# A change to a kernel

A Trainium2 kernel in raw Bass for eight cores. Each change is traced through the code before it is run; then its result is given, and at the end why.

## The inputs

The reference program's inputs, by name, type and shape, before any split over the cores:

~~~text
L0_attn_x: float32 [4, 4096, 1024]
L0_attn_wq: float32 [1024, 1024]
L0_attn_wk: float32 [256, 1024]
L0_attn_wv: float32 [256, 1024]
L0_attn_wo: float32 [1024, 1024]
L0_attn_q_norm_w: float32 [64]
L0_attn_k_norm_w: float32 [64]
L0_ffn_W_r: float32 [1024, 1024]
L0_ffn_W_k: float32 [1024, 1024]
L0_ffn_W_v: float32 [1024, 1024]
L0_ffn_mu_r: float32 [1024]
L0_ffn_mu_k: float32 [1024]
~~~

## The kernel

This version passes the check below. Parts that the changes do not touch are left out, as marked.

~~~python
import numpy as np
import concourse.bass as bass
import concourse.mybir as mybir
from concourse.bass_utils import run_bass_kernel_spmd
F32 = mybir.dt.float32
AF = mybir.ActivationFunctionType
ALU = mybir.AluOpType
AX = mybir.AxisListType
D = 1024
NCH = 8
NH = 16
B, L = 4, 4096
CORE_T = 2048
HALO = 16
TILE = 512
NT = CORE_T // TILE
KW = TILE + HALO
VW = TILE + 32
QB = 32
KB = 48
NPAIR = TILE // (2 * QB)
PAIR0 = [QB * (4 * (p // 2) + p % 2) for p in range(NPAIR)]
NEG = -1e30
NB = 11
SEG = 7
SLOTS = NB * SEG
NRING = 10
J_KV, J_Q, J_K, J_R, J_V, J_O = 0, 1, 3, 5, 7, 9
FIRST = {"xn": 0, "xk": 21, "xr": 35, "ka": 49, "o": 63}
TIDX = {"xn": 0, "xk": 1, "xr": 2, "ka": 3, "o": 4}
SEG_RAW = {0: 0, 2: 1, 5: 3}
SEG_S = {1: 2, 3: 3, 4: 1, 6: 4}
S_SEG = {1: 4, 2: 1, 3: 3, 4: 6}
def seg_at(t, k):
    return k if t > 0 or k not in (1, 2) else 3 - k
def seg_done(o):
    return 3 if o in (1, 2) else o + 1
def _mask(first):
    sl = np.array([2.0 ** (-0.5 * (h + 1)) for h in range(NH)], dtype=np.float64)
    m = np.full((4, QB, 2, 2, 2, KB), NEG, dtype=np.float64)
    for g in range(4):
        for par in range(2):
            for b in range(2):
                for i in range(QB):
                    for sub in range(2):
                        for j in range(i, i + 17):
                            if first and sub == 0 and j < 16:
                                continue
                            m[g, i, par, b, sub, j] = sl[4 * g + 2 * b + par] * (j - i - 16)
    return m.astype(np.float32).reshape(128, 8 * KB)
# ... lines 51 to 55 left out
    blk = np.zeros((128, 128), dtype=np.float32)
# ... lines 57 to 65 left out
def build_program():
    nc = bass.Bass("TRN2", target_bir_lowering=False)
    inp = lambda name, shape: nc.dram_tensor(name, shape, F32, kind="ExternalInput").ap()
    xin = inp("xin", [D, HALO + CORE_T])
    yout = nc.dram_tensor("yout", [D, CORE_T], F32, kind="ExternalOutput").ap()
    w_raw = inp("w_raw", [NB * 4 * 128, 1024])
    w_sum = nc.dram_tensor("w_sum", [NB * 4 * 128, 1024], F32, kind="Internal").ap()
# ... lines 73 to 83 left out
    sb = lambda name, shape: nc.alloc_sbuf_tensor(name, shape, F32).ap()
    pm = lambda name, shape: nc.alloc_psum_tensor(name, shape, F32).ap()
    xbuf = sb("xbuf", [128, NCH * TILE])
    xnbuf = sb("xnbuf", [128, NCH * (TILE + 1)])
    xrbuf = sb("xrbuf", [128, NCH * TILE])
    xkbuf = sb("xkbuf", [128, NCH * TILE])
    qbuf = sb("qbuf", [128, NCH * TILE])
# ... lines 91 to 99 left out
    aux = sb("aux", [128, 1024])
# ... lines 101 to 109 left out
    blk = sb("blk", [128, 128])
# ... lines 111 to 118 left out
    htmp = sb("htmp", [128, HALO])
    khsq = sb("khsq", [128, 2 * HALO])
    psA = pm("psA", [128, 512])
    psB = pm("psB", [128, 512])
    psC = pm("psC", [128, 512])
    psX = pm("psX", [128, 1024])
    psY = pm("psY", [128, 512])
    psZ = pm("psZ", [128, 1024])
    EPS_LN = scal[:, 0:1]
    EPS_RM = scal[:, 1:2]
    chunks = lambda b, w: b.rearrange("p (c t) -> p c t", t=w)
    X3 = chunks(xbuf, TILE)
    XNB = chunks(xnbuf, TILE + 1)
    XN = XNB[:, :, 1:TILE + 1]
    XP = XNB[:, :, 0:TILE]
    KA = XN
    XR3 = chunks(xrbuf, TILE)
    XK3 = chunks(xkbuf, TILE)
    Q4 = qbuf.rearrange("p (b u k v q) -> p b u k v q", b=2, u=2, v=2, q=QB)
    QS = chunks(qbuf, 2 * TILE)
    R3 = chunks(rbuf, TILE)
    K3 = chunks(kbuf, KW)
    VT3 = chunks(vtbuf, VW)
# ... lines 142 to 144 left out
    XH3 = chunks(xhbuf, HALO)
# ... lines 146 to 149 left out
    SRC = {"xn": XN, "xk": XK3, "xr": XR3, "ka": KA}
    BCAST = [psX[:, 0:512], psX[:, 512:1024], psY[:, 0:512], psZ[:, 512:1024]]
    stat = pbuf[0][:, 0:512]
    rows = pbuf[0][:, 0:512]
    def source(j):
        return "xn" if j < J_K else "xk" if j < J_R else "xr" if j < J_V else "ka" if j < J_O else "o"
    def out_view(j, m, n):
        if j == J_KV:
            return (K3, VT3)[m][:, :, HALO + 256 * n: HALO + 256 * n + 256]
        if j < J_K:
            return Q4[:, :, m, 8 * n:8 * n + 8, j - J_Q, :]
        buf = KA if j < J_R else R3
        c = 4 * m + 2 * ((j - 1) % 2)
        return buf[:, c:c + 2, 256 * n: 256 * n + 256]
    def q_chunk(c):
        return Q4[:, c % 2, c // 4, :, c // 2 % 2, :]
    by_block = lambda v: v.rearrange("p (k q) -> p k q", q=QB)
    by_block2 = lambda v: v.rearrange("p c (k q) -> p c k q", q=QB)
    opnd = lambda o: ring[:, 1024 * (o % NRING): 1024 * (o % NRING) + 1024]
# ... lines 169 to 171 left out
    w_count = lambda o: 16 * sum(1 for i in range(o % NRING, o + 1, NRING) if not is_sum0(i))
    st_count = lambda o: 16 * sum(1 for i in range(o % NRING, o + 1, NRING) if is_sum0(i))
    def c11_scalar(t, j):
        return 7 * t + min(j + 1, 7)
    sem = lambda name: nc.semaphore(name).__enter__()
    with nc.Block() as block:
        d_const, d_mask, d_xh, d_y = sem("d_const"), sem("d_mask"), sem("d_xh"), sem("d_y")
# ... lines 179 to 181 left out
        d_aux = sem("d_aux")
        d_w = [sem("d_w%d" % i) for i in range(NRING)]
        d_st = [sem("d_st%d" % i) for i in range(NRING)]
        t_seg, t_stat, t_halo, t_kvh, t_khms = sem("t_seg"), sem("t_stat"), sem("t_halo"), sem("t_kvh"), sem("t_khms")
        t_vtr, t_krms, t_qrms, t_rb = sem("t_vtr"), sem("t_krms"), sem("t_qrms"), sem("t_rb")
        t_qk, t_tr, t_pv = sem("t_qk"), sem("t_tr"), sem("t_pv")
        v_init, v_sum, v_fold, v_var, v_rstd, v_xm, v_xn = (sem("v_init"), sem("v_sum"), sem("v_fold"), sem("v_var"),
                                                           sem("v_rstd"), sem("v_xm"), sem("v_xn"))
        v_hvar, v_xh, v_kh = sem("v_hvar"), sem("v_xh"), sem("v_kh")
        v_xk, v_xr = sem("v_xk"), sem("v_xr")
        v_t = [sem("v_t%d" % (i + 1)) for i in range(4)]
        v_u2, v_c22a, v_c22, v_c21, v_c12, v_c11 = (sem("v_u2"), sem("v_c22a"), sem("v_c22"), sem("v_c21"),
                                                    sem("v_c12"), sem("v_c11"))
# ... lines 195 to 198 left out
        s_kvh, s_khsq, s_khstd = sem("s_kvh"), sem("s_khsq"), sem("s_khstd")
        s_s1, s_c11, s_ka, s_sig = sem("s_s1"), sem("s_c11"), sem("s_ka"), sem("s_sig")
# ... lines 201 to 203 left out
        def sync_program(SY):
# ... lines 205 to 208 left out
            def load(o):
                t, j, s = o // SLOTS, (o % SLOTS) // SEG, o % SEG
                if is_sum0(o):
                    return
                p = o - NRING
                if p >= 0:
                    SY.wait_ge(t_seg, seg_done(p))
                    if p < SLOTS:
                        if p % SEG == 0:
                            SY.wait_ge(v_sum, 4 * (p // SEG) + 3)
                        elif p % SEG in (1, 2):
                            SY.wait_ge(v_sum, 4 * (p // SEG) + 4)
                        if is_sum0(p):
                            SY.wait_ge(d_st[p % NRING], st_count(p))
                if s in SEG_RAW:
                    src = raw_dram(j, SEG_RAW[s])
                else:
                    src = sum_dram(j, SEG_S[s])
                    first = SEG * j + s
                    SY.wait_ge(d_st[first % NRING], st_count(first))
                SY.dma_start(out=opnd(o), in_=src).then_inc(d_w[o % NRING], 16)
            def load_aux(j):
                if j > 0:
                    SY.wait_ge(v_sum, 4 * (j - 1) + 3)
                    SY.wait_ge(t_kvh, 2)
                SY.dma_start(out=aux[:, :], in_=raw_dram(j, 2)).then_inc(d_aux, 16)
            def store_sum(j, i):
                o = SEG * j + S_SEG[i]
                SY.wait_ge(v_sum, 4 * j + i)
                SY.dma_start(out=sum_dram(j, i), in_=opnd(o)).then_inc(d_st[o % NRING], 16)
            def store_y(t, j, m, n):
                c = 4 * m + 2 * (j - J_O)
                if (m, n) == (0, 0):
                    SY.wait_ge(v_c11, 4 * t + j - J_V + 1)
                else:
                    SY.wait_ge(g_stage, 3 * (4 * t + j - J_V) + {(1, 1): 1, (1, 0): 2, (0, 1): 3}[m, n])
                SY.dma_start(out=yout3[:, c:c + 2, TILE * t + 256 * n:TILE * t + 256 * n + 256],
                             in_=R3[:, c:c + 2, 256 * n:256 * n + 256]).then_inc(d_y, 16)
# ... lines 247 to 298 left out
        def tensor_program(T):
            def ln_stat(t):
                T.wait_ge(v_fold, 2 * t + 3)
                T.matmul(psX[:, 0:512], onesd[:, :], XK3[:, 4, :], start=True, stop=True)
                T.wait_ge(v_fold, 2 * t + 4)
                T.matmul(psX[:, 512:1024], onesd[:, :], XK3[:, 0, :], start=True, stop=True).then_inc(t_stat, 1)
            def moving(name, u, n):
                if name == "o":
                    return [Q4[:, c % 2, u, 8 * n:8 * n + 8, c // 2, :] for c in range(4)]
                return [SRC[name][:, 4 * u + c, 256 * n:256 * n + 256] for c in range(4)]
            def segment(t, k):
                j, s = k // SEG, k % SEG
                o, bi = SLOTS * t + k, NB * t + j
                name = source(j)
                ti = 5 * t + TIDX[name]
                if is_sum0(o):
                    T.wait_ge(v_sum, 4 * j + SEG_S[s])
                else:
                    T.wait_ge(d_w[o % NRING], w_count(o))
                if s == 0:
                    bank, mov = A3, moving(name, 0, 0)
                    if name == "xn" and j == J_KV:
                        T.wait_ge(v_xn, 2 * t + 4 if t else 1)
                    elif j == J_K:
                        T.wait_ge(v_xk, 8 * t + 8)
                    elif j == J_R:
                        T.wait_ge(v_xr, 8 * t + 8)
                    elif j == J_V:
                        T.wait_ge(s_ka, 8 * t + 8)
                    elif j == J_O:
                        T.wait_ge(s_o, NPAIR * t + NPAIR)
                    if bi > 0:
                        if 1 <= j <= J_V:
                            T.wait_ge(s_c11, c11_scalar(t, j - 1))
                        else:
                            T.wait_ge(v_c11, 4 * t + max(j - J_V, 0))
                elif s == 1:
                    bank, mov = C3, [T3D[1][:, ch, :] for ch in range(4)]
                    T.wait_ge(v_t[1], ti + 1)
                    T.wait_ge(v_c21, bi)
                elif s == 2:
                    bank, mov = A3, moving(name, 1, 0)
                    T.wait_ge(s_s1, bi + 1)
                    if o == 2:
                        T.wait_ge(v_xn, 2)
                elif s == 3:
                    bank, mov = C3, [T3D[2][:, ch, :] for ch in range(4)]
                    T.wait_ge(v_t[2], ti + 1)
                    T.wait_ge(v_u2, bi + 1)
                elif s == 4:
                    bank, mov = B3, [T3D[0][:, ch, :] for ch in range(4)]
                    T.wait_ge(v_t[0], ti + 1)
                    T.wait_ge(v_c12, bi)
                elif s == 5:
                    bank, mov = C3, [T3D[3][:, ch, :] for ch in range(4)]
                    T.wait_ge(v_t[3], ti + 1)
                    T.wait_ge(v_c22a, bi + 1)
                else:
                    bank, mov = B3, moving(name, 1, 1)
                    T.wait_ge(v_c22, bi + 1)
                w = opnd(o)
                for ch in range(4):
                    for co in range(2):
                        out = by_block(bank[:, co, :]) if name == "o" and s in SEG_RAW else bank[:, co, :]
                        mm = T.matmul(out, w[:, 256 * ch + 128 * co: 256 * ch + 128 * co + 128], mov[ch], start=(s in (0, 1, 4) and ch == 0 and co == 0),
                                      stop=(ch == 3), skip_group_check=True)
                mm.then_inc(t_seg, 1)
            def qk(t, p):
                if p == 0:
# ... lines 368 to 381 left out
            def transposes(t, p):
                T.wait_ge(v_norm, NPAIR * t + p + 1)
                T.wait_ge(s_pt, NPAIR * t + p)
                for kv in range(4):
                    tr = T.transpose(psY[:, 128 * kv:128 * kv + 128], pbuf[p % 2][:, 128 * kv:128 * kv + 128],
                                     ident[:, :])
                tr.then_inc(t_tr, 1)
            def pv(t, p):
                T.wait_ge(s_pt, NPAIR * t + p + 1)
                T.wait_ge(s_o, NPAIR * t + p)
                for b in range(2):
                    for sub in range(2):
                        for par in range(2):
                            out = psZ[64 * par:64 * par + 64, 512 * sub + 128 * b:512 * sub + 128 * b + 128]
                            vc = 256 * p + 128 * b + 64 * par
                            mm = T.matmul(out, vbuf[64 * sub:64 * sub + KB, vc:vc + 64],
                                          ptbuf[64 * sub:64 * sub + KB, 256 * par + 128 * b:256 * par + 128 * b + 128],
                                          start=True, stop=True, tile_position=(64 * sub, 64 * par))
                mm.then_inc(t_pv, 1)
            def rms_rows(ci, a, group, first, last):
                return T.matmul(psZ[32 * group:32 * group + 32, 0:512], sel[:, 32 * a:32 * a + 32], R3[:, ci, :],
                                start=first, stop=last, tile_position=(0, 32 * group), skip_group_check=True)
            def rms_bcast(group, a, out):
                return T.matmul(out, selT[32 * group:32 * group + 32, 128 * a:128 * a + 128],
                                rows[32 * group:32 * group + 32, :], start=True, stop=True,
                                tile_position=(32 * group, 0))
            def kv_halo(m):
                for co in range(2):
                    for ci in range(NCH):
                        w = (opnd(0) if ci < 4 else opnd(2)) if m == 0 else (aux if ci < 4 else opnd(5))
                        cc = 256 * (ci % 4) + 128 * co
                        mm = T.matmul(psZ[:, HALO * (2 * m + co):HALO * (2 * m + co) + HALO], w[:, cc:cc + 128],
                                      XH3[:, ci, :], start=(ci == 0), stop=(ci == NCH - 1))
                mm.then_inc(t_kvh, 1)
            T.wait_ge(v_init, 1)
            T.wait_ge(d_xh, 16)
            T.wait_ge(s_hsq, 1)
            for ci in range(NCH):
                T.matmul(psY[:, 0:HALO], onesd[:, :], XH3[:, ci, :], start=(ci == 0), stop=(ci == NCH - 1))
            for ci in range(NCH):
                mm = T.matmul(psY[:, HALO:2 * HALO], onesd[:, :], XHSQ3[:, ci, :], start=(ci == 0), stop=(ci == NCH - 1))
            mm.then_inc(t_halo, 1)
            for h, (mean, msq) in enumerate(((psX[:, 0:256], psX[:, 512:768]), (psB[:, 0:256], psC[:, 0:256]))):
                if h == 1:
                    T.wait_ge(v_xh, 1)
                    T.wait_ge(d_w[0], w_count(0))
                    T.wait_ge(d_w[2], w_count(2))
                    kv_halo(0)
                T.wait_ge(v_fold, 2 * h + 1)
                T.matmul(mean, onesd[:, :], XK3[:, 4, 256 * h:256 * h + 256], start=True, stop=True)
                T.wait_ge(v_fold, 2 * h + 2)
                T.matmul(msq, onesd[:, :], XK3[:, 0, 256 * h:256 * h + 256], start=True, stop=True).then_inc(t_stat, 1)
            for t in range(NT):
                for k in range(SLOTS):
                    if t == 0 and k == 2:
                        T.wait_ge(d_aux, 16)
                        T.wait_ge(d_w[5], w_count(5))
                        kv_halo(1)
                    if t == 0 and k == 3:
                        T.wait_ge(d_const, 16 * 8)
                        T.wait_ge(s_khsq, 1)
                        T.matmul(psZ[:, 64:96], blk[:, :], khsq[:, :], start=True, stop=True).then_inc(t_khms, 1)
                    if k == 9:
                        T.wait_ge(v_c21, NB * t + 1)
                        T.wait_ge(v_c12, NB * t + 1)
                        if t == 0:
                            T.wait_ge(s_kvh, 2)
                        else:
                            T.wait_ge(v_hcopy, t)
                        T.wait_ge(v_xm, 2 * t + 4)
                        for p in range(NPAIR):
                            for b in range(2):
# ... lines 454 to 478 left out
                    if k == 26:
# ... lines 480 to 482 left out
                        rms_bcast(2, 1, psY[:, 0:512])
                        rms_bcast(3, 1, psZ[:, 512:1024]).then_inc(t_rb, 1)
                    if k == 27:
                        T.wait_ge(v_app, 10 * t + 8)
                        rms_bcast(0, 1, psX[:, 0:512])
                        rms_bcast(1, 1, psX[:, 512:1024]).then_inc(t_rb, 1)
                    if 29 <= k <= 50 and (k - 29) % 3 == 0:
                        qk(t, (k - 29) // 3)
# ... lines 491 to 494 left out
                    if k == 55 and t + 1 < NT:
                        T.wait_ge(v_sub, NPAIR * (t + 1))
                        ln_stat(t + 1)
                    segment(t, seg_at(t, k))
        def vector_program(V):
            def make_sum(j, i):
                o = SEG * j + S_SEG[i]
                p = o - NRING
                if p >= 0:
                    V.wait_ge(t_seg, seg_done(p))
                    if is_sum0(p):
                        V.wait_ge(d_st[p % NRING], st_count(p))
                a11, a12, a22 = SEG * j, SEG * j + 2, SEG * j + 5
                s1, s2 = SEG * j + S_SEG[1], SEG * j + S_SEG[2]
                if i == 1:
                    V.wait_ge(d_aux, 16 * (j + 1))
                    V.wait_ge(d_w[a22 % NRING], w_count(a22))
                    op = V.tensor_tensor(opnd(o), aux[:, :], opnd(a22), op=ALU.add)
                elif i == 2:
                    V.wait_ge(d_w[a11 % NRING], w_count(a11))
                    op = V.tensor_tensor(opnd(o), opnd(s1), opnd(a11), op=ALU.subtract)
                elif i == 3:
                    op = V.tensor_tensor(opnd(o), opnd(a11), aux[:, :], op=ALU.subtract)
                else:
                    V.wait_ge(d_w[a12 % NRING], w_count(a12))
                    op = V.tensor_tensor(opnd(o), opnd(a12), opnd(s2), op=ALU.subtract)
                op.then_inc(v_sum, 1)
            def ln_fold(t, part):
                XKV = xkbuf.rearrange("p (s c t) -> p s c t", s=2, t=TILE)
                if part == 0:
                    V.wait_ge(s_sq, 2 * t + 8)
                    V.tensor_tensor(XK3[:, 0:4, :], XK3[:, 0:4, :], XK3[:, 4:8, :], op=ALU.add)
                elif part == 1:
                    V.tensor_tensor(XK3[:, 4:8, :], X3[:, 0:4, :], X3[:, 4:8, :], op=ALU.add)
                elif part == 2:
                    V.tensor_tensor(XKV[:, :, 0:2, :], XKV[:, :, 0:2, :], XKV[:, :, 2:4, :], op=ALU.add)
                else:
                    V.tensor_tensor(XKV[:, :, 0, :], XKV[:, :, 0, :], XKV[:, :, 1, :], op=ALU.add).then_inc(v_fold, 2)
            def ln_var(t):
                V.wait_ge(s_m2, t + 2)
                V.tensor_tensor(stat, psX[:, 512:1024], stat, op=ALU.subtract).then_inc(v_var, 1)
            def ln_rstd(t):
                V.wait_ge(s_std, t + 2)
                V.reciprocal(stat, stat)
            def ln_center(t, half):
                x = X3[:, 4 * half:4 * half + 4, :]
                V.wait_ge(s_m2, t + 2)
                V.tensor_tensor(x, x, psX[:, 0:512].unsqueeze(1).broadcast_to([128, 4, 512]),
                                op=ALU.subtract).then_inc(v_xm, 1)
            def ln_scale(t, half):
                V.tensor_tensor(XN[:, 4 * half:4 * half + 4, :], X3[:, 4 * half:4 * half + 4, :],
                                stat.unsqueeze(1).broadcast_to([128, 4, 512]), op=ALU.mult).then_inc(v_xn, 1)
            def shift_diff(half):
                c = slice(4 * half, 4 * half + 4)
                V.tensor_tensor(XR3[:, c, :], XN[:, c, :], XP[:, c, :], op=ALU.subtract)
            def mix(dst, mu, c, done):
                V.scalar_tensor_tensor(dst[:, c, :], XR3[:, c, :], mu[:, c:c + 1], XP[:, c, :],
                                       op0=ALU.mult, op1=ALU.add).then_inc(done, 1)
            def make_t_o(t, i):
                V.wait_ge(t_seg, SLOTS * t + FIRST["o"] - (2, 5, 3, 1)[i])
                V.wait_ge(s_o, NPAIR * t + NPAIR)
                for b in range(2):
                    o = lambda u, n: Q4[:, b, u, 8 * n:8 * n + 8, :, :]
                    T = [tbuf[x].rearrange("p (v b k q) -> p b k v q", v=2, b=2, q=QB)[:, b] for x in range(4)]
# ... lines 559 to 567 left out
            def make_t(t, name, i):
                if name == "o":
                    make_t_o(t, i)
                    return
                src = SRC[name]
                f = FIRST[name]
                if t > 0 or name != "xn":
                    V.wait_ge(t_seg, SLOTS * t + f - (2, 5, 3, 1)[i])
                if i == 0:
                    if name == "ka":
                        V.wait_ge(s_ka, 8 * t + 8)
                    op = V.tensor_tensor(T3D[0], src[:, 0:4, 256:512], src[:, 0:4, 0:256], op=ALU.subtract)
                elif i == 1:
                    op = V.tensor_tensor(T3D[1], src[:, 4:8, 256:512], T3D[0], op=ALU.subtract)
                elif i == 2:
                    op = V.tensor_tensor(T3D[2], src[:, 4:8, 256:512], src[:, 0:4, 256:512], op=ALU.subtract)
                else:
                    op = V.tensor_tensor(T3D[3], src[:, 4:8, 0:256], T3D[1], op=ALU.subtract)
                op.then_inc(v_t[i], 1)
            def evacuate(t, k):
                j, s = k // SEG, k % SEG
                shaped = by_block2 if J_Q <= j < J_K else lambda v: v
                bi = NB * t + j
                staged = j >= J_V
                after = 3 * (4 * t + max(j - J_V, 0) - 1) if (j == 0 and t > 0) or j > J_V else None
                if s in (0, 2) and not (s == 2 and staged):
                    return
                V.wait_ge(t_seg, seg_done(SEG * bi + s))
                if s == 1:
                    V.wait_ge(s_s1, bi + 1)
                    if after is not None:
                        V.wait_ge(g_stage, after + 3)
                    V.tensor_tensor(U2V, S1V, C3, op=ALU.add).then_inc(v_u2, 1)
                elif s == 2:
                    dst = out_view(j, 0, 0)
                    if j < J_O:
                        V.wait_ge(s_sig, 6 * t + 6)
                        V.tensor_tensor(dst, A3, dst, op=ALU.mult).then_inc(v_c11, 1)
                    else:
                        V.wait_ge(g_x, 8 * t + 4 * (j - J_O) + 1)
                        V.tensor_tensor(dst, A3, dst, op=ALU.add).then_inc(v_c11, 1)
                elif s == 3:
                    if after is not None:
                        V.wait_ge(g_stage, after + 1)
                    V.tensor_tensor(C22V, S1V, C3, op=ALU.add).then_inc(v_c22a, 1)
                elif s == 4:
                    V.tensor_tensor(C22V if staged else out_view(j, 1, 1), shaped(C22V), shaped(B3),
                                    op=ALU.add).then_inc(v_c22, 1)
                elif s == 5:
                    V.tensor_tensor(S1V if staged else out_view(j, 1, 0), shaped(S1V), shaped(C3),
                                    op=ALU.add).then_inc(v_c21, 1)
                else:
                    V.tensor_tensor(U2V if staged else out_view(j, 0, 1), shaped(U2V), shaped(B3),
                                    op=ALU.add).then_inc(v_c12, 1)
# ... lines 622 to 636 left out
            def softmax_b(t, p):
                P3 = pbuf[p % 2].rearrange("p (s k) -> p s k", k=64)[:, :, 0:KB]
                V.wait_ge(s_exp, NPAIR * t + p + 1)
                V.tensor_reduce(psum_l[:, 0:8], P3, axis=AX.X, op=ALU.add)
                V.drain()
                V.reciprocal(psum_l[:, 8:16], psum_l[:, 0:8])
                V.drain()
                V.tensor_tensor(P3, P3, psum_l[:, 8:16].unsqueeze(-1).broadcast_to([128, 8, KB]),
                                op=ALU.mult).then_inc(v_norm, 1)
# ... lines 646 to 650 left out
            MEAN, MSQ = (psX[:, 0:256], psB[:, 0:256]), (psX[:, 512:768], psC[:, 0:256])
            def add_quarter(h, i):
                tk = slice(256 * h, 256 * h + 256)
                V.wait_ge(d_x0[4 * h + i], 16)
                if i == 1:
                    V.wait_ge(d_x0[4 * h], 16)
                V.tensor_tensor(AX2[:, :, tk], X3[:, 0:2, tk] if i == 1 else AX2[:, :, tk],
                                X3[:, 2 * i:2 * i + 2, tk], op=ALU.add)
                V.wait_ge(s_sq, 4 * h + i + 1)
                V.tensor_tensor(AS2[:, :, tk], XK3[:, 0:2, tk] if i == 1 else AS2[:, :, tk],
                                XK3[:, 2 * i:2 * i + 2, tk], op=ALU.add)
                V.drain()
            def fold_half(h):
                tk = slice(256 * h, 256 * h + 256)
                V.tensor_tensor(XK3[:, 4, tk], AX2[:, 0, tk], AX2[:, 1, tk], op=ALU.add).then_inc(v_fold, 1)
                V.tensor_tensor(XK3[:, 0, tk], AS2[:, 0, tk], AS2[:, 1, tk], op=ALU.add).then_inc(v_fold, 1)
            def var_half(h):
                st = stat[:, 256 * h:256 * h + 256]
                V.wait_ge(s_m2, h + 1)
                V.tensor_tensor(st, MSQ[h], st, op=ALU.subtract).then_inc(v_var, 1)
            def center_piece(h, c):
                x = X3[:, c:c + 4, 256 * h:256 * h + 256]
                V.tensor_tensor(x, x, MEAN[h].unsqueeze(1).broadcast_to([128, 4, 256]),
                                op=ALU.subtract).then_inc(v_xm, 1)
            def rstd_half(h):
                st = stat[:, 256 * h:256 * h + 256]
                V.wait_ge(s_std, h + 1)
                V.reciprocal(st, st)
                V.drain()
            def scale_piece(h, c):
                tk = slice(256 * h, 256 * h + 256)
                V.tensor_tensor(XN[:, c:c + 4, tk], X3[:, c:c + 4, tk],
                                stat[:, tk].unsqueeze(1).broadcast_to([128, 4, 256]), op=ALU.mult).then_inc(v_xn, 1)
            for i in range(1, 4):
                add_quarter(0, i)
            fold_half(0)
            V.wait_ge(s_hm2, 1)
            V.tensor_tensor(htmp[:, :], psY[:, HALO:2 * HALO], htmp[:, :], op=ALU.subtract).then_inc(v_hvar, 1)
            V.tensor_tensor(XH3, XH3, psY[:, 0:HALO].unsqueeze(1).broadcast_to([128, NCH, HALO]), op=ALU.subtract)
            add_quarter(1, 1)
            V.wait_ge(s_hstd, 1)
            V.reciprocal(htmp[:, :], htmp[:, :])
            V.drain()
            V.tensor_tensor(XH3, XH3, htmp[:, :].unsqueeze(1).broadcast_to([128, NCH, HALO]),
                            op=ALU.mult).then_inc(v_xh, 1)
            V.drain()
            V.tensor_copy(XNB[:, :, 0], XH3[:, :, HALO - 1])
            var_half(0)
            center_piece(0, 0)
            add_quarter(1, 2)
            rstd_half(0)
            scale_piece(0, 0)
            center_piece(0, 4)
            add_quarter(1, 3)
            fold_half(1)
            scale_piece(0, 4)
            make_sum(0, 1)
            V.drain()
            make_sum(0, 2)
            var_half(1)
            center_piece(1, 0)
            center_piece(1, 4)
            rstd_half(1)
            scale_piece(1, 0)
            scale_piece(1, 4)
            V.drain()
            make_t(0, "xn", 0)
            V.drain()
            make_t(0, "xn", 1)
            for t in range(NT):
                for k in range(SLOTS):
                    V.drain()
                    if k > 0:
                        evacuate(t, seg_at(t, k - 1))
                    elif t > 0:
                        evacuate(t - 1, SLOTS - 1)
                    if t == 0:
# ... lines 728 to 746 left out
                    if t == 0 and k == 4:
# ... lines 748 to 751 left out
                        V.scalar_tensor_tensor(K3[:, :, 0:HALO], K3[:, :, 0:HALO], knw[:, 0:1], KHSQ3,
                                               op0=ALU.mult, op1=ALU.mult).then_inc(v_kh, 1)
                    if t == 0:
                        if k in (2, 3):
# ... lines 756 to 760 left out
                    elif 1 <= k < 9:
                        mix(XR3, mur, k - 1, v_xr)
                    if k == 20:
                        V.tensor_copy(XNB[:, :, 0], XNB[:, :, TILE])
                    if k == 24:
                        V.wait_ge(s_rrows, t + 1)
                        V.reciprocal(rows, rows).then_inc(v_rrows, 1)
                    if k == 25:
                        V.wait_ge(t_rb, 3 * t + 1)
                        for c in range(2):
                            V.scalar_tensor_tensor(K3[:, c, HALO:KW], K3[:, c, HALO:KW], knw[:, 0:1],
                                                   psX[:, 512 * c:512 * c + 512], op0=ALU.mult,
                                                   op1=ALU.mult).then_inc(v_app, 1)
                        for c in range(2):
                            V.scalar_tensor_tensor(q_chunk(4 + c), q_chunk(4 + c), qnw[:, 0:1],
                                                   by_block(BCAST[2 + c]), op0=ALU.mult,
                                                   op1=ALU.mult).then_inc(v_app, 1)
                    if k == 26:
                        V.wait_ge(t_rb, 3 * t + 2)
# ... lines 780 to 793 left out
                    if t + 1 < NT:
# ... lines 795 to 803 left out
                        if k in (65, 66):
                            if k == 65:
                                V.wait_ge(t_seg, SLOTS * t + 63)
                            ln_scale(t + 1, k - 65)
                        if k in (67, 68):
# ... lines 809 to 814 left out
        def scalar_program(S):
            def evacuate(t, k):
                j, s = k // SEG, k % SEG
                bi = NB * t + j
                if s == 0:
                    S.wait_ge(t_seg, seg_done(SEG * bi))
                    if bi > 0:
                        if j == 0 or j > J_V:
                            S.wait_ge(g_stage, 3 * (4 * t + max(j - J_V, 0) - 1) + 2)
                        else:
                            S.wait_ge(v_c21, bi)
                    S.copy(s1buf[:, :], psA[:, :]).then_inc(s_s1, 1)
                elif s == 2 and j < J_V:
                    S.wait_ge(t_seg, seg_done(SEG * bi + 2))
                    dst = out_view(j, 0, 0)
                    if j < J_K:
                        S.copy(dst, A3 if j == J_KV else by_block2(A3)).then_inc(s_c11, 1)
                    elif j < J_R:
                        S.activation(dst, A3, AF.Relu).then_inc(s_c11, 1)
                        S.drain()
                        S.activation(dst, dst, AF.Square).then_inc(s_ka, 1)
                    else:
                        S.activation(dst, A3, AF.Sigmoid).then_inc(s_c11, 1)
                elif s in (4, 5, 6) and J_K <= j < J_V:
                    done, m, n = {4: (v_c22, 1, 1), 5: (v_c21, 1, 0), 6: (v_c12, 0, 1)}[s]
                    dst = out_view(j, m, n)
                    S.wait_ge(done, bi + 1)
                    if j < J_R:
                        S.activation(dst, dst, AF.Relu)
                        S.drain()
                        S.activation(dst, dst, AF.Square).then_inc(s_ka, 1)
                    else:
                        S.activation(dst, dst, AF.Sigmoid).then_inc(s_sig, 1)
            def ln_square(t, half):
                c = slice(4 * half, 4 * half + 4)
                S.wait_ge(d_x[half], 16 * t)
                S.activation(XK3[:, c, :], X3[:, c, :], AF.Square).then_inc(s_sq, 1)
            def ln_m2(t):
                S.wait_ge(t_stat, t + 2)
                S.activation(stat, psX[:, 0:512], AF.Square).then_inc(s_m2, 1)
            def ln_std(t):
                S.wait_ge(v_var, t + 2)
                S.activation(stat, stat, AF.Sqrt, bias=EPS_LN).then_inc(s_std, 1)
            S.dma_start(out=XH3, in_=xin3[:, :, 0:HALO]).then_inc(d_xh, 16)
            S.dma_start(out=scal[:, :], in_=c_scal[:, :]).then_inc(d_scal, 16)
            def square_quarter(h, i):
                tk = slice(256 * h, 256 * h + 256)
                S.wait_ge(d_x0[4 * h + i], 16)
                S.activation(XK3[:, 2 * i:2 * i + 2, tk], X3[:, 2 * i:2 * i + 2, tk], AF.Square).then_inc(s_sq, 1)
            def m2_half(h, mean):
                S.wait_ge(t_stat, h + 1)
                S.activation(stat[:, 256 * h:256 * h + 256], mean, AF.Square).then_inc(s_m2, 1)
            def std_half(h):
                st = stat[:, 256 * h:256 * h + 256]
                S.wait_ge(v_var, h + 1)
                S.activation(st, st, AF.Sqrt, bias=EPS_LN).then_inc(s_std, 1)
# ... lines 871 to 877 left out
            square_quarter(1, 1)
            S.wait_ge(v_hvar, 1)
            S.wait_ge(d_scal, 16)
            S.activation(htmp[:, :], htmp[:, :], AF.Sqrt, bias=EPS_LN).then_inc(s_hstd, 1)
            m2_half(0, psX[:, 0:256])
            square_quarter(1, 2)
# ... lines 884 to 887 left out
            for t in range(NT):
                for k in range(SLOTS):
                    if k > 0:
                        evacuate(t, seg_at(t, k - 1))
                    if t == 0 and k == 2:
                        S.wait_ge(t_kvh, 2)
                        S.copy(K3[:, :, 0:HALO], psZ[:, 0:32].rearrange("p (c t) -> p c t", t=HALO)).then_inc(s_kvh, 1)
                        S.copy(VT3[:, :, 0:HALO],
                               psZ[:, 32:64].rearrange("p (c t) -> p c t", t=HALO)).then_inc(s_kvh, 1)
                        S.drain()
                        S.activation(KHSQ3, K3[:, :, 0:HALO], AF.Square).then_inc(s_khsq, 1)
                    if t == 0 and k == 3:
                        S.wait_ge(t_khms, 1)
                        S.activation(khsq[:, :], psZ[:, 64:96], AF.Sqrt, bias=EPS_RM).then_inc(s_khstd, 1)
                    if k == 9:
                        S.wait_ge(v_c12, NB * t + 1)
                        S.wait_ge(d_y, 16 * 8 * t)
                        S.drain()
                        S.activation(R3[:, 6:8, :], K3[:, :, HALO:KW], AF.Square).then_inc(s_ksq, 1)
                        S.wait_ge(t_vtr, t + 1)
                        S.copy(vbuf[:, 0:1024], psX[:, :])
                        S.copy(vbuf[:, 1024:2048], psZ[:, :]).then_inc(s_v, 1)
                    if k in (15, 21):
                        S.drain()
                    if k == 15:
                        S.wait_ge(v_c12, NB * t + 2)
                        S.activation(by_block2(R3[:, 0:2, :]), Q4[:, :, 0, :, 0, :], AF.Square).then_inc(s_qsq, 1)
                        S.activation(by_block2(R3[:, 4:6, :]), Q4[:, :, 1, :, 0, :], AF.Square).then_inc(s_qsq, 1)
                    if k == 21:
                        S.wait_ge(t_krms, t + 1)
                        S.wait_ge(v_c21, NB * t + 3)
                        S.activation(by_block2(R3[:, 6:8, :]), Q4[:, :, 1, :, 1, :], AF.Square).then_inc(s_qsq, 1)
                        S.wait_ge(v_c12, NB * t + 3)
# ... lines 921 to 979 left out
_NC_CACHE = [None]
def _operands(wt, cols):
    out = []
    for m in range(2):
        for kh in range(2):
            w = wt[512 * kh:512 * kh + 512, cols[m]:cols[m] + 256]
            out.append(w.reshape(4, 128, 256).transpose(1, 0, 2).reshape(128, 1024))
    return out
def kernel(L0_attn_x, L0_attn_wq, L0_attn_wk, L0_attn_wv, L0_attn_wo,
# ... lines 989 to 999 left out
    qnw = f32c(np.tile(np.asarray(L0_attn_q_norm_w), 2)[:, None])
    knw = f32c(np.tile(np.asarray(L0_attn_k_norm_w), 2)[:, None])
    mur = f32c(np.asarray(L0_ffn_mu_r).reshape(NCH, 128).T)
    muk = f32c(np.asarray(L0_ffn_mu_k).reshape(NCH, 128).T)
    scal = f32c(np.tile(np.array([1e-5, 0.01], dtype=np.float32), (128, 1)))
# ... lines 1005 to 1031 left out
~~~

## The check

Each version is built for the chip and then run in the instruction-level simulator with its race detector on. The run must end, and the outputs must be finite and agree with the reference within bounds. A version can fail by a data race, a semaphore race, a deadlock, NaN or inf, wrong values, a read of memory that it has not written, or a refusal by the build. The simulator fills memory that was never written with NaN and refuses most reads of bytes that still belong to an earlier tile.

## Change 1, to the kernel above

~~~diff
--- before.py
+++ after.py
@@ -29,12 +29,13 @@
 FIRST = {"xn": 0, "xk": 21, "xr": 35, "ka": 49, "o": 63}
 TIDX = {"xn": 0, "xk": 1, "xr": 2, "ka": 3, "o": 4}
 SEG_RAW = {0: 0, 2: 1, 5: 3}
+SEG_OF = {0: 0, 1: 2, 3: 5}
 SEG_S = {1: 2, 3: 3, 4: 1, 6: 4}
 S_SEG = {1: 4, 2: 1, 3: 3, 4: 6}
-def seg_at(t, k):
-    return k if t > 0 or k not in (1, 2) else 3 - k
+DIRECT = [(0, 0), (2, 0), (1, 1), (3, 1), (2, 0), (0, 0), (3, 1), (1, 1)]
+HW = HALO + TILE // 2
 def seg_done(o):
-    return 3 if o in (1, 2) else o + 1
+    return {0: 5, 2: 7, 5: 6}.get(o, 0) if o < SEG else o + 1
 def _mask(first):
     sl = np.array([2.0 ** (-0.5 * (h + 1)) for h in range(NH)], dtype=np.float64)
     m = np.full((4, QB, 2, 2, 2, KB), NEG, dtype=np.float64)
@@ -84,7 +85,7 @@
     sb = lambda name, shape: nc.alloc_sbuf_tensor(name, shape, F32).ap()
     pm = lambda name, shape: nc.alloc_psum_tensor(name, shape, F32).ap()
     xbuf = sb("xbuf", [128, NCH * TILE])
-    xnbuf = sb("xnbuf", [128, NCH * (TILE + 1)])
+    xnbuf = sb("xnbuf", [128, NCH * KW])
     xrbuf = sb("xrbuf", [128, NCH * TILE])
     xkbuf = sb("xkbuf", [128, NCH * TILE])
     qbuf = sb("qbuf", [128, NCH * TILE])
@@ -128,9 +129,9 @@
     EPS_RM = scal[:, 1:2]
     chunks = lambda b, w: b.rearrange("p (c t) -> p c t", t=w)
     X3 = chunks(xbuf, TILE)
-    XNB = chunks(xnbuf, TILE + 1)
-    XN = XNB[:, :, 1:TILE + 1]
-    XP = XNB[:, :, 0:TILE]
+    XNB = chunks(xnbuf, KW)
+    XN = XNB[:, :, HALO:KW]
+    XP = XNB[:, :, HALO - 1:KW - 1]
     KA = XN
     XR3 = chunks(xrbuf, TILE)
     XK3 = chunks(xkbuf, TILE)
@@ -182,12 +183,12 @@
         d_aux = sem("d_aux")
         d_w = [sem("d_w%d" % i) for i in range(NRING)]
         d_st = [sem("d_st%d" % i) for i in range(NRING)]
-        t_seg, t_stat, t_halo, t_kvh, t_khms = sem("t_seg"), sem("t_stat"), sem("t_halo"), sem("t_kvh"), sem("t_khms")
+        t_seg, t_stat, t_halo, t_khms = sem("t_seg"), sem("t_stat"), sem("t_halo"), sem("t_khms")
         t_vtr, t_krms, t_qrms, t_rb = sem("t_vtr"), sem("t_krms"), sem("t_qrms"), sem("t_rb")
         t_qk, t_tr, t_pv = sem("t_qk"), sem("t_tr"), sem("t_pv")
         v_init, v_sum, v_fold, v_var, v_rstd, v_xm, v_xn = (sem("v_init"), sem("v_sum"), sem("v_fold"), sem("v_var"),
                                                            sem("v_rstd"), sem("v_xm"), sem("v_xn"))
-        v_hvar, v_xh, v_kh = sem("v_hvar"), sem("v_xh"), sem("v_kh")
+        v_hvar, v_kh = sem("v_hvar"), sem("v_kh")
         v_xk, v_xr = sem("v_xk"), sem("v_xr")
         v_t = [sem("v_t%d" % (i + 1)) for i in range(4)]
         v_u2, v_c22a, v_c22, v_c21, v_c12, v_c11 = (sem("v_u2"), sem("v_c22a"), sem("v_c22"), sem("v_c21"),
@@ -212,7 +213,8 @@
                     return
                 p = o - NRING
                 if p >= 0:
-                    SY.wait_ge(t_seg, seg_done(p))
+                    if seg_done(p) > 0:
+                        SY.wait_ge(t_seg, seg_done(p))
                     if p < SLOTS:
                         if p % SEG == 0:
                             SY.wait_ge(v_sum, 4 * (p // SEG) + 3)
@@ -230,7 +232,7 @@
             def load_aux(j):
                 if j > 0:
                     SY.wait_ge(v_sum, 4 * (j - 1) + 3)
-                    SY.wait_ge(t_kvh, 2)
+                    SY.wait_ge(t_seg, 4)
                 SY.dma_start(out=aux[:, :], in_=raw_dram(j, 2)).then_inc(d_aux, 16)
             def store_sum(j, i):
                 o = SEG * j + S_SEG[i]
@@ -318,7 +320,7 @@
                 if s == 0:
                     bank, mov = A3, moving(name, 0, 0)
                     if name == "xn" and j == J_KV:
-                        T.wait_ge(v_xn, 2 * t + 4 if t else 1)
+                        T.wait_ge(v_xn, 2 * t + 4)
                     elif j == J_K:
                         T.wait_ge(v_xk, 8 * t + 8)
                     elif j == J_R:
@@ -338,13 +340,11 @@
                     T.wait_ge(v_c21, bi)
                 elif s == 2:
                     bank, mov = A3, moving(name, 1, 0)
-                    T.wait_ge(s_s1, bi + 1)
-                    if o == 2:
-                        T.wait_ge(v_xn, 2)
+                    T.wait_ge(s_s1, bi)
                 elif s == 3:
                     bank, mov = C3, [T3D[2][:, ch, :] for ch in range(4)]
                     T.wait_ge(v_t[2], ti + 1)
-                    T.wait_ge(v_u2, bi + 1)
+                    T.wait_ge(v_u2, bi)
                 elif s == 4:
                     bank, mov = B3, [T3D[0][:, ch, :] for ch in range(4)]
                     T.wait_ge(v_t[0], ti + 1)
@@ -352,7 +352,7 @@
                 elif s == 5:
                     bank, mov = C3, [T3D[3][:, ch, :] for ch in range(4)]
                     T.wait_ge(v_t[3], ti + 1)
-                    T.wait_ge(v_c22a, bi + 1)
+                    T.wait_ge(v_c22a, bi)
                 else:
                     bank, mov = B3, moving(name, 1, 1)
                     T.wait_ge(v_c22, bi + 1)
@@ -405,14 +405,32 @@
                 return T.matmul(out, selT[32 * group:32 * group + 32, 128 * a:128 * a + 128],
                                 rows[32 * group:32 * group + 32, :], start=True, stop=True,
                                 tile_position=(32 * group, 0))
-            def kv_halo(m):
-                for co in range(2):
-                    for ci in range(NCH):
-                        w = (opnd(0) if ci < 4 else opnd(2)) if m == 0 else (aux if ci < 4 else opnd(5))
-                        cc = 256 * (ci % 4) + 128 * co
-                        mm = T.matmul(psZ[:, HALO * (2 * m + co):HALO * (2 * m + co) + HALO], w[:, cc:cc + 128],
-                                      XH3[:, ci, :], start=(ci == 0), stop=(ci == NCH - 1))
-                mm.then_inc(t_kvh, 1)
+            def direct(i):
+                quad, kh = DIRECT[i]
+                half = i // 4
+                T.wait_ge(v_xn, 2 * half + kh + 1)
+                if quad == 2:
+                    T.wait_ge(d_aux, 16)
+                    w = aux
+                else:
+                    T.wait_ge(d_w[SEG_OF[quad]], w_count(SEG_OF[quad]))
+                    w = opnd(SEG_OF[quad])
+                kv = quad // 2
+                for ch in range(4):
+                    c = 4 * kh + ch
+                    for co in range(2):
+                        if half == 0:
+                            out = (psZ[:, 512 * co:512 * co + HW] if kv == 0 else (psA, psY)[co][:, 0:HW])
+                            mov = XNB[:, c, 0:HW]
+                        else:
+                            col = 512 * kv + 256 * co
+                            out = psX[:, col:col + 256]
+                            mov = XNB[:, c, HW:KW]
+                        first = i in (0, 1, 4, 5) and ch == 0 and (half == 0 or co == 0)
+                        mm = T.matmul(out, w[:, 256 * ch + 128 * co:256 * ch + 128 * co + 128], mov,
+                                      start=first, stop=(i in (2, 3, 6, 7) and ch == 3), skip_group_check=True)
+                if i > 0:
+                    mm.then_inc(t_seg, 1)
             T.wait_ge(v_init, 1)
             T.wait_ge(d_xh, 16)
             T.wait_ge(s_hsq, 1)
@@ -423,27 +441,27 @@
             mm.then_inc(t_halo, 1)
             for h, (mean, msq) in enumerate(((psX[:, 0:256], psX[:, 512:768]), (psB[:, 0:256], psC[:, 0:256]))):
                 if h == 1:
-                    T.wait_ge(v_xh, 1)
-                    T.wait_ge(d_w[0], w_count(0))
-                    T.wait_ge(d_w[2], w_count(2))
-                    kv_halo(0)
+                    direct(0)
                 T.wait_ge(v_fold, 2 * h + 1)
                 T.matmul(mean, onesd[:, :], XK3[:, 4, 256 * h:256 * h + 256], start=True, stop=True)
                 T.wait_ge(v_fold, 2 * h + 2)
                 T.matmul(msq, onesd[:, :], XK3[:, 0, 256 * h:256 * h + 256], start=True, stop=True).then_inc(t_stat, 1)
+            for i in range(1, 4):
+                direct(i)
+            T.wait_ge(v_xm, 2)
+            T.wait_ge(v_var, 1)
+            direct(4)
+            T.wait_ge(d_const, 16 * 8)
+            T.wait_ge(s_khsq, 1)
+            T.matmul(psZ[:, 64:96], blk[:, :], khsq[:, :], start=True, stop=True).then_inc(t_khms, 1)
+            for i in range(5, 8):
+                direct(i)
             for t in range(NT):
                 for k in range(SLOTS):
-                    if t == 0 and k == 2:
-                        T.wait_ge(d_aux, 16)
-                        T.wait_ge(d_w[5], w_count(5))
-                        kv_halo(1)
-                    if t == 0 and k == 3:
-                        T.wait_ge(d_const, 16 * 8)
-                        T.wait_ge(s_khsq, 1)
-                        T.matmul(psZ[:, 64:96], blk[:, :], khsq[:, :], start=True, stop=True).then_inc(t_khms, 1)
                     if k == 9:
                         T.wait_ge(v_c21, NB * t + 1)
                         T.wait_ge(v_c12, NB * t + 1)
+                        T.wait_ge(v_c22, NB * t + 1)
                         if t == 0:
                             T.wait_ge(s_kvh, 2)
                         else:
@@ -495,13 +513,15 @@
                     if k == 55 and t + 1 < NT:
                         T.wait_ge(v_sub, NPAIR * (t + 1))
                         ln_stat(t + 1)
-                    segment(t, seg_at(t, k))
+                    if t > 0 or k >= SEG:
+                        segment(t, k)
         def vector_program(V):
             def make_sum(j, i):
                 o = SEG * j + S_SEG[i]
                 p = o - NRING
                 if p >= 0:
-                    V.wait_ge(t_seg, seg_done(p))
+                    if seg_done(p) > 0:
+                        V.wait_ge(t_seg, seg_done(p))
                     if is_sum0(p):
                         V.wait_ge(d_st[p % NRING], st_count(p))
                 a11, a12, a22 = SEG * j, SEG * j + 2, SEG * j + 5
@@ -590,11 +610,19 @@
                 bi = NB * t + j
                 staged = j >= J_V
                 after = 3 * (4 * t + max(j - J_V, 0) - 1) if (j == 0 and t > 0) or j > J_V else None
+                if bi == 0:
+                    if s == 6:
+                        V.wait_ge(t_seg, 6)
+                        V.tensor_copy(VT3[:, 0, HW:KW], psX[:, 512:768]).then_inc(v_c21, 1)
+                        V.tensor_copy(VT3[:, 1, HW:KW], psX[:, 768:1024]).then_inc(v_c12, 1)
+                        V.wait_ge(t_seg, 7)
+                        V.tensor_copy(K3[:, :, HW:KW], psX[:, 0:512].rearrange("p (c t) -> p c t", c=2)).then_inc(v_c22, 1)
+                    return
                 if s in (0, 2) and not (s == 2 and staged):
                     return
                 V.wait_ge(t_seg, seg_done(SEG * bi + s))
                 if s == 1:
-                    V.wait_ge(s_s1, bi + 1)
+                    V.wait_ge(s_s1, bi)
                     if after is not None:
                         V.wait_ge(g_stage, after + 3)
                     V.tensor_tensor(U2V, S1V, C3, op=ALU.add).then_inc(v_u2, 1)
@@ -691,29 +719,28 @@
             V.wait_ge(s_hstd, 1)
             V.reciprocal(htmp[:, :], htmp[:, :])
             V.drain()
-            V.tensor_tensor(XH3, XH3, htmp[:, :].unsqueeze(1).broadcast_to([128, NCH, HALO]),
-                            op=ALU.mult).then_inc(v_xh, 1)
-            V.drain()
-            V.tensor_copy(XNB[:, :, 0], XH3[:, :, HALO - 1])
+            V.tensor_tensor(XNB[:, :, 0:HALO], XH3, htmp[:, :].unsqueeze(1).broadcast_to([128, NCH, HALO]),
+                            op=ALU.mult)
             var_half(0)
             center_piece(0, 0)
-            add_quarter(1, 2)
             rstd_half(0)
             scale_piece(0, 0)
             center_piece(0, 4)
+            V.drain()
+            scale_piece(0, 4)
+            add_quarter(1, 2)
             add_quarter(1, 3)
             fold_half(1)
-            scale_piece(0, 4)
+            var_half(1)
+            center_piece(1, 0)
+            rstd_half(1)
+            scale_piece(1, 0)
+            center_piece(1, 4)
+            V.drain()
+            scale_piece(1, 4)
             make_sum(0, 1)
             V.drain()
             make_sum(0, 2)
-            var_half(1)
-            center_piece(1, 0)
-            center_piece(1, 4)
-            rstd_half(1)
-            scale_piece(1, 0)
-            scale_piece(1, 4)
-            V.drain()
             make_t(0, "xn", 0)
             V.drain()
             make_t(0, "xn", 1)
@@ -721,7 +748,7 @@
                 for k in range(SLOTS):
                     V.drain()
                     if k > 0:
-                        evacuate(t, seg_at(t, k - 1))
+                        evacuate(t, k - 1)
                     elif t > 0:
                         evacuate(t - 1, SLOTS - 1)
                     if t == 0:
@@ -761,7 +788,7 @@
                     elif 1 <= k < 9:
                         mix(XR3, mur, k - 1, v_xr)
                     if k == 20:
-                        V.tensor_copy(XNB[:, :, 0], XNB[:, :, TILE])
+                        V.tensor_copy(XNB[:, :, HALO - 1], XNB[:, :, KW - 1])
                     if k == 24:
                         V.wait_ge(s_rrows, t + 1)
                         V.reciprocal(rows, rows).then_inc(v_rrows, 1)
@@ -816,6 +843,8 @@
             def evacuate(t, k):
                 j, s = k // SEG, k % SEG
                 bi = NB * t + j
+                if bi == 0:
+                    return
                 if s == 0:
                     S.wait_ge(t_seg, seg_done(SEG * bi))
                     if bi > 0:
@@ -888,12 +917,13 @@
             for t in range(NT):
                 for k in range(SLOTS):
                     if k > 0:
-                        evacuate(t, seg_at(t, k - 1))
+                        evacuate(t, k - 1)
                     if t == 0 and k == 2:
-                        S.wait_ge(t_kvh, 2)
-                        S.copy(K3[:, :, 0:HALO], psZ[:, 0:32].rearrange("p (c t) -> p c t", t=HALO)).then_inc(s_kvh, 1)
-                        S.copy(VT3[:, :, 0:HALO],
-                               psZ[:, 32:64].rearrange("p (c t) -> p c t", t=HALO)).then_inc(s_kvh, 1)
+                        S.wait_ge(t_seg, 2)
+                        S.copy(K3[:, :, 0:HW], psZ.rearrange("p (c t) -> p c t", c=2)[:, :, 0:HW]).then_inc(s_kvh, 1)
+                        S.wait_ge(t_seg, 3)
+                        S.copy(VT3[:, 0, 0:HW], psA[:, 0:HW]).then_inc(s_c11, 1)
+                        S.copy(VT3[:, 1, 0:HW], psY[:, 0:HW]).then_inc(s_kvh, 1)
                         S.drain()
                         S.activation(KHSQ3, K3[:, :, 0:HALO], AF.Square).then_inc(s_khsq, 1)
                     if t == 0 and k == 3:
@@ -901,6 +931,7 @@
                         S.activation(khsq[:, :], psZ[:, 64:96], AF.Sqrt, bias=EPS_RM).then_inc(s_khstd, 1)
                     if k == 9:
                         S.wait_ge(v_c12, NB * t + 1)
+                        S.wait_ge(v_c22, NB * t + 1)
                         S.wait_ge(d_y, 16 * 8 * t)
                         S.drain()
                         S.activation(R3[:, 6:8, :], K3[:, :, HALO:KW], AF.Square).then_inc(s_ksq, 1)
~~~

### Trace

1. The diff, in order.
- Constants: SEG_OF, DIRECT and HW = 272 added; seg_at removed; seg_done remapped for o < 7.
- xnbuf: chunk width 513 to 528, so XN, XP and XNB move.
- Semaphores t_kvh and v_xh removed.
- Sync: load skips t_seg when seg_done is 0; load_aux waits t_seg 4.
- Tensor: v_xn, s_s1, v_u2 and v_c22a thresholds; kv_halo becomes direct(i) on psZ, psA, psY, psX; khms matmul moved; tile 0's first seven segments dropped.
- Vector: make_sum wait; bi == 0 evacuation; prologue reordered; k == 20 columns.
- Scalar: bi == 0 returns; k == 2 copies; v_c22 wait at k == 9.

2. Does `direct` pair weights, chunks and outputs correctly? `_operands` numbers operands 2m+kh. DIRECT's first half is (0,0), (2,0), (1,1), (3,1). SEG_RAW puts raw 0, 1, 3 in slots 0, 2, 5 and aux holds raw 2, agreeing with SEG_OF. `kv = quad // 2` is m, and chunk `4 * kh + ch` matches. The moving operand is XNB columns 0:272 (halo plus 256 tokens), then 272:528. Width 272 and width 256 both fit one bank. The arithmetic is the plain product.

3. Accumulation flags. For i = 0 both co start, in psZ's two banks; for i = 1, psA and psY. i = 2 and 3 add without start. For i = 4 (kv 1) only co 0 starts, at psX[512:768], which clears that whole bank's bits; co 1 at 768:1024 then overwrites, and later chunks add. i = 5 does the same in psX[0:512]; 6 and 7 add. The Trainium skill's PSUM page says a first matmul clears the bank's bits and a later one overwrites where they are clear, with matmuls completing in program order. The two column groups of one bank are therefore sound.

4. Is XNB ready for each direct? scale_piece gives v_xn 1 to 4 in the order (0,0), (0,4), (1,0), (1,4). `2 * half + kh + 1` yields 1,1,2,2,3,3,4,4. The halo columns 0:16 are written by the multiply with no increment, but rstd_half(0) ends in `V.drain()` before the first scale_piece, so v_xn 1 covers them. XH3 and htmp were drained before that multiply. XNB column 15, the first of XP, equals the old last halo column, and the k == 20 copy moves 527 to 15, after the vector queue has waited for t_seg 7.

5. Do the banks have earlier readers? psY: the halo statistics are read by Vector before v_xn 1, and by Scalar before s_hm2, which Vector awaited. psX: direct(4) waits `v_xm` 2 and `v_var` 1, covering both center_piece(0,*) reads and var_half(0); Scalar's m2 read precedes s_m2, which Vector awaited. psB and psC are untouched by direct. Nothing is left unordered.

6. Concurrent banks. t_seg after direct(1..7) is 1..7. Scalar waits 2, copies psZ while direct(3) writes psA and psY; waits 3, copies psA and psY while direct(4) writes psX. The khms matmul writes psZ[64:96] after s_khsq, issued after these copies and a drain. At t_seg 6 Vector copies psX[512:1024] while direct(7) writes psX[0:512], another bank; the K copy waits 7. No pair shares a bank.

7. Weight buffers. opnd(0) is used by directs 0 and 5, opnd(2) by 2 and 7, opnd(5) by 3 and 6, aux by 1 and 4. seg_done gives 5, 7, 6, and load_aux waits 4; all agree.

8. Could slots 1, 3, 4, 6, whose seg_done is now 0, be overwritten early? make_sum(1,1) is o = 11 over slot 1: it waits d_st[1], and make_sum(0,4)'s read is on the same engine with the vector loop's `V.drain()` between them. o = 13 over slot 3 waits d_st[3]. load(14) over slot 4 waits only d_st[4], after v_sum 1, while make_sum(0,2) reads slot 4 as s1. load(12), over slot 2, waits `v_sum` 4 and t_seg 7. If loads are issued ascending on the sync queue, load(14) follows that wait. The issuing loop is left out (lines 247 to 298), so the ascending order is not printed. load(16) waits d_st[6], behind v_sum 4, slot 6's only vector use.

9. Counters at tile 0. s_s1, v_u2 and v_c22a lose one increment each; their waits drop from bi+1 to bi. At bi = 1 they ask 1, given by j = 1; at the last bi = 43, 43. Scalar evacuation returns for bi 0, matching. v_c21, v_c12, v_c22 and s_c11 each still get one for bi 0, so s = 4 and s = 6 thresholds and `c11_scalar(0, 0)` = 1 hold. s_kvh still reaches 2. No semaphore has gained a second incrementing engine.

10. Bank reuse by j = 1: psA waits s_c11 1, which is the psA copy itself. psC waits v_c21 1 and psB waits v_c12 1, both later than the vector reads of those banks. At k = 9 the transposes overwrite psX after v_c21, v_c12 and the added v_c22, and psZ after s_kvh 2. The khms readback of psZ precedes the vector k == 4 work on K3's halo, though the wait line there (748 to 751) is left out.

11. Deadlock? Tensor direct(0) needs v_xn 1, hence s_std 1. Scalar does m2_half(0) before square_quarter(1,2); the position of std_half(0) is left out, but the old rstd_half(0) also preceded add_quarter(1,3) and fold_half(1). Tensor then needs v_fold 3 and 4, which Vector reaches after scale_piece(0,4) without a Tensor wait. var_half(1) needs t_stat 2, issued before direct(1). direct(4) needs v_xn 3; khms needs Scalar's k == 2, which needs t_seg 3. Vector's loop needs t_khms through Scalar, then t_seg 6 and 7. No cycle appears. d_const is now awaited before direct(5); its loads are not printed, while load_aux(1) asks of Tensor only t_seg 4, ahead of that wait.

12. Same-engine hazards in the prologue. center(0,4), drain, scale(0,4); center(1,0), the drain inside rstd_half(1), scale(1,0); center(1,4), drain, scale(1,4). make_sum(0,2) follows a drain after make_sum(0,1), and make_t(0) reads XN after that drain. AX2 and AS2 placement is left out. scale_piece(0,0) ran amid the quarters before; scale(0,4) now precedes add_quarter(1,2), but writes only columns 0:256 while the quarters use 256:512 of their views.

13. K3 and VT3 coverage. Scalar writes 0:272 of both chunks of each, Vector 272:528; together all of KW. Scalar's Square at k == 9 waits v_c12 and the added v_c22, and drains its own earlier copies. psZ's view is 2 by 512 cut at 272, matching K3[:, :, 0:HW]. xnbuf grows by 480 bytes per partition; the total cannot be formed.

14. Weighing: no printed fault remains. The riskiest new access is load(14) into slot 4 against make_sum(0,2)'s read, closed by load(12)'s v_sum 4 wait ahead of it on the sync queue, assuming ascending loads. Second is the psX overwrite by direct(4), closed by `T.wait_ge(v_xm, 2)` and `T.wait_ge(v_var, 1)`. The forecast is a pass, with the remaining doubt on the unprinted sync lines.

Verdict before the run: it passes the check (chance of passing: 82 in 100).

### Result

The version passed the check.

## Why change 1 passed

A near version failed with a data race:

~~~text
PsumBankConflict: PSUM bank conflict (core 0): PE WRITE(psX) and the earlier DVE READ(psX) both use PSUM bank 3, partitions 0-31, and nothing orders them: the earlier instruction is DVE instruction #56 and engine PE is only synchronized with DVE instructions through #55.
Prior Instruction I-5656 : DVE TensorCopy out=[dt.float32@kbuf_set+272:[[1056, 128], [528, 2], [1, 256]]] in=[dt.float32@psX_set:[[1024, 128], [1, 512]]]  update:S[v_c22]++1
[cut]
~~~

From that version to this one:

~~~diff
--- before.py
+++ after.py
@@ -462,4 +462,5 @@
                         T.wait_ge(v_c21, NB * t + 1)
                         T.wait_ge(v_c12, NB * t + 1)
+                        T.wait_ge(v_c22, NB * t + 1)
                         if t == 0:
                             T.wait_ge(s_kvh, 2)
@@ -931,4 +932,5 @@
                     if k == 9:
                         S.wait_ge(v_c12, NB * t + 1)
+                        S.wait_ge(v_c22, NB * t + 1)
                         S.wait_ge(d_y, 16 * 8 * t)
                         S.drain()
~~~

The easiest place to break was the tensor block at `k == 9`, which writes psX. The new tile-0 branch of `evacuate` increments in the order `v_c21`, `v_c12`, `v_c22`, and the last instruction is the K copy from `psX[:, 0:512]`. In the kernel before the change, segments 4, 5 and 6 incremented `v_c22`, `v_c21`, `v_c12` in that order on the vector queue, so a wait on `v_c12` also covered `v_c22`. The new order takes that away.

`T.wait_ge(v_c22, NB * t + 1)` restores it. The near version lacks that line, and its message names the pair: a PE write to psX against the DVE TensorCopy into `kbuf` that updates `v_c22`, both in PSUM bank 3. PE was synchronized only through DVE #55, and the copy is #56, one instruction past what the other waits reach.

The deciding rule comes from the message: two engines on one bank and the same partitions need an order. The Trainium skill's PSUM page says the same per bank and 32-partition quadrant.

The same wait on the scalar queue orders the K copy before the Square that reads `K3[:, :, HALO:KW]`. Its absence alone is not run.

The trace in hindsight. The forecast was right. Step 10 decided it: the psX overwrite comes "after v_c21, v_c12 and the added v_c22"; step 13 gave the scalar counterpart. The last step ranked load(14) and direct(4) as riskier, while the near run broke at the place of step 10.



Step 8 rested on the load order in left-out sync lines, step 11 on the unprinted place of `std_half(0)` and the const loads, and step 12 on the unprinted views AX2 and AS2. Step 10 took the transposes into psX from left-out lines; the near message confirms a PE write to psX there. The pass shows that the simulator found no race or deadlock at these places; it settles nothing about the chip.

To carry over. When a change reorders the increments of one engine's evacuations, check each later reuse of the bank and each reader of the result that waits on only some of those semaphores: a wait that covered the last evacuation through queue order may no longer do so.
